# A change to a kernel

A Trainium2 kernel in raw Bass. Each change is traced through the code before it is run; then its result is given, and at the end why.

## The inputs

From the reference program:

~~~python
kernel_name = 'mk_adj_preln_d1_adj_512_8aa2f9'
_drawn_inputs = setup_inputs
def setup_inputs(seed: int = 0):
    np.random.seed(seed)
    _w = jnp.asarray
    def _rec_inputs():
        import jax
        import jax.numpy as jnp
        _gk = jax.random.key(seed)
        x = -0.0002928 + 1 * jax.random.normal(jax.random.fold_in(_gk, 1), (64, 256, 512), jnp.float32)
        _a = jax.random.bernoulli(jax.random.fold_in(_gk, 2), 0.015625, (64, 256, 256))
        _a = jnp.logical_or(_a, jnp.swapaxes(_a, -1, -2))
        _a = jnp.logical_or(_a, jnp.eye(256, dtype=bool))
        adj = _a
        return x, adj
    x, adj = _rec_inputs()
    def _L0_gnn_setup():
        import jax, jax.numpy as jnp
        import numpy as np
        HEAD_NUM = 8
        THRESHOLD = 0.1
        NEG = -10000000000.0
        COS_EPS = 1e-08
        B, S, D = (8, 1024, 512)
        D_OUT = 512
        key = jax.random.key(seed)
        ks = jax.random.split(key, 12)
        embs = jax.random.normal(ks[0], (B, S, D), dtype=jnp.float32)
        lengths = jax.random.randint(ks[1], (B,), S // 2, S + 1)
        pad = jnp.arange(S)[None, :] >= lengths[:, None]
        score_mask = pad[:, :, None] | pad[:, None, :]
        sc = 1.0 / np.sqrt(D)
        mk = lambda k, shp: jax.random.normal(k, shp, dtype=jnp.float32) * sc
        return {'embs': embs, 'score_mask': score_mask, 'map_w': mk(ks[2], (D, D)), 'map_b': jnp.zeros((D,), jnp.float32), 'q_w': mk(ks[3], (D, D)), 'q_b': jnp.zeros((D,), jnp.float32), 'k_w': mk(ks[4], (D, D)), 'k_b': jnp.zeros((D,), jnp.float32), 'gcn_map_w': mk(ks[5], (D_OUT, D)), 'gcn_map_b': jnp.zeros((D_OUT,), jnp.float32), 'gcn_W': jax.random.normal(ks[6], (D_OUT // HEAD_NUM, D_OUT // HEAD_NUM), dtype=jnp.float32) * (1.0 / np.sqrt(D_OUT // HEAD_NUM))}
    _L0_gnn_all = _L0_gnn_setup()
    _L0_gnn_in = {k: v for k, v in _L0_gnn_all.items() if k in ('map_w', 'map_b', 'q_w', 'q_b', 'k_w', 'k_b', 'gcn_map_w', 'gcn_map_b', 'gcn_W', )}
    del _L0_gnn_all
    return {
        "x": x,
        "adj": adj,
        "L0_gnn_map_w": _L0_gnn_in["map_w"],
        "L0_gnn_map_b": _L0_gnn_in["map_b"],
        "L0_gnn_q_w": _L0_gnn_in["q_w"],
        "L0_gnn_q_b": _L0_gnn_in["q_b"],
        "L0_gnn_k_w": _L0_gnn_in["k_w"],
        "L0_gnn_k_b": _L0_gnn_in["k_b"],
        "L0_gnn_gcn_map_w": _L0_gnn_in["gcn_map_w"],
        "L0_gnn_gcn_map_b": _L0_gnn_in["gcn_map_b"],
        "L0_gnn_gcn_W": _L0_gnn_in["gcn_W"],
    }
def setup_inputs(seed=0):
    import zlib
    import numpy as np
    out = dict(_drawn_inputs(seed))
    spreads = {'L0_gnn_map_b': (0.0, 0.8),
     'L0_gnn_q_b': (0.0, 0.8),
     'L0_gnn_k_b': (0.0, 0.8),
     'L0_gnn_gcn_map_b': (0.0, 0.1)}
    factors = {'L0_gnn_map_w': 6.816, 'L0_gnn_q_w': 8.0, 'L0_gnn_k_w': 8.0}
    for name, (base, spread) in spreads.items():
        noise = np.random.default_rng([zlib.crc32(name.encode()), seed]).standard_normal(out[name].shape)
        drawn = base * np.exp(spread * noise) if base else spread * noise
        out[name] = jnp.asarray(drawn.astype(out[name].dtype))
    for name, factor in factors.items():
        out[name] = (out[name] * factor).astype(out[name].dtype)
    return out
~~~

## The kernel

This version passes the check below. Parts that the changes do not touch are left out, as marked.

~~~python
from contextlib import ExitStack
import concourse.bass as bass
from concourse import mybir
ALU = mybir.AluOpType
ACT = mybir.ActivationFunctionType
F32 = mybir.dt.float32
F16 = mybir.dt.float16
I32 = mybir.dt.int32
U8 = mybir.dt.uint8
P = 128
HEADS = 8
BIG = 3.0e38
NEG = -1.0e10
THRESHOLD = 0.1
LN_EPS = 1e-5
COS_EPS = 1e-8
U_H = 2.0**6
U_W = 2.0**6
U_M = 2.0**3
U_QK = 2.0**1
U_V = 2.0**5
U_N = 2.0**8
U_A = 2.0**15
SQ = 2.0**-12
SCORE = 1.0 / (8.0 * U_QK * U_QK)
RSQRT_MAGIC = float(0x5F3759DF - 0x400000)
class Batch:
    def __init__(self, j, c):
        self.j, self.c, self.parity = j, c, c % 2
    def count(self, per, k=0):
        return self.j * (2 * per) + (self.c * per + k)
    def of_parity(self, k):
        return self.j * 16 + (self.c // 2 + k) * 16
    def __add__(self, d):
        return Batch(self.j, self.c + d)
def wait(engine, semaphore, value):
    if isinstance(value, int) and value <= 0:
        return
    engine.wait_ge(semaphore, value)
def gnn_layer(nc, x, adj, wm_t, bm, wq_t, bq, wk_t, bk, wg, bg, gw_t, out):
    NB, S, D = x.shape
    T = S // P
    KC = D // P
    DK = D // HEADS
    VW = DK + 1
    G = 2
    CG = KC // G
# ... lines 48 to 51 left out
    with ExitStack() as ctx:
        def sb(name, shape, dt):
            return ctx.enter_context(nc.sbuf_tensor(name, shape, dt))
        def sem(name):
            return ctx.enter_context(nc.semaphore(name))
# ... lines 57 to 81 left out
        h_halves = sb("h_halves", [P, T, 2, D], F16)
        ht = sb("ht", [P, T, 2 * KC, P], F16)
        m32 = sb("m32", [P, KC, S], F32)
        m_hi = sb("m_hi", [P, KC, S], F16)
# ... lines 86 to 99 left out
        n_pairs = sb("n_pairs", [P, KC, 2, 2, S], F16)
        v32 = sb("v32", [P, T, D], F32)
        wg_sb = [qk32[n][:, :, :].rearrange("p k s -> p (k s)").rearrange("p (c f) -> p c f", f=D) for n in "kq"]
        v_hi = [sb(f"v_hi{i}", [P, T, HEADS, VW], F16) for i in range(2)]
# ... lines 104 to 107 left out
        neg_max = [sb(f"neg_max{i}", [P, T], F32) for i in range(2)]
        expo = [sb(f"expo{i}", [P, T, S], F32) for i in range(2)]
        attn = [sb(f"attn{i}", [P, T, S], F32) for i in range(2)]
        at_halves = [sb(f"at_halves{i}", [P, T, 2, S], F16) for i in range(2)]
        at_t = [sb(f"at_t{i}", [P, T, 2, T, P], F16) for i in range(4)]
        z_sum = [sb(f"z_sum{i}", [P, T, HEADS], F32) for i in range(2)]
        o_sb = [sb(f"o_sb{i}", [P, T, HEADS, VW], F32) for i in range(2)]
        den = sb("den", [P, T, HEADS], F32)
        z_unit = sb("z_unit", [P, T, HEADS], F32)
        rden = sb("rden", [P, T, HEADS], F32)
        r_row = sb("r_row", [P, T, HEADS], F32)
        y = [sb(f"y{i}", [P, T, D], F32) for i in range(2)]
        ps_proj = [ctx.enter_context(nc.psum_tensor(f"ps_proj{i}", [P, D], F32)) for i in range(2)]
        ps_s = [ctx.enter_context(nc.psum_tensor(f"ps_s{i}", [P, T, S], F32)) for i in range(2)]
        ps_c = [ctx.enter_context(nc.psum_tensor(f"ps_c{i}", [P, T, S], F32)) for i in range(2)]
        ps_bias = ctx.enter_context(nc.psum_tensor("ps_bias", [P, D], F32))
        ps_o = ctx.enter_context(nc.psum_tensor("ps_o", [P, D], F32))
        ps_o_head = ps_o[:, 0:T * VW].rearrange("p (t w) -> p t w", t=T)
        ps_ss = ps_o[:, 256:256 + T * HEADS].rearrange("p (t h) -> p t h", t=T)
        wts_loaded = {n: sem(f"wts_loaded_{n}") for n in ("m", "q", "k", "g", "b")}
        consts_steps = sem("consts_steps")
        gw_cleared = sem("gw_cleared")
        wv_made = sem("wv_made")
        w_hi_made = sem("w_hi_made")
        w_lo_made = sem("w_lo_made")
        bias_made = sem("bias_made")
        bias_v_made = sem("bias_v_made")
        v_cols_set = sem("v_cols_set")
        x_loaded = [sem(f"x_loaded{i}") for i in range(2)]
        adj_loaded = [sem(f"adj_loaded{i}") for i in range(2)]
# ... lines 138 to 144 left out
        h_hi_made = sem("h_hi_made")
        h_lo_made = sem("h_lo_made")
        h_turned = sem("h_turned")
        m_ready = sem("m_ready")
        m32_made = sem("m32_made")
        m_hi_made = sem("m_hi_made")
        m_lo_made = sem("m_lo_made")
# ... lines 152 to 158 left out
        rn_ready = sem("rn_ready")
        n32_made = sem("n32_made")
        n_hi_made = sem("n_hi_made")
        n_hi_again = sem("n_hi_again")
        n_lo_made = sem("n_lo_made")
        v_ready = sem("v_ready")
        v32_made = sem("v32_made")
        v_hi_made = sem("v_hi_made")
        v_lo_made = sem("v_lo_made")
        qk_ready = {n: sem(f"{n}_ready") for n in "qk"}
        qk32_made = {n: sem(f"{n}32_made") for n in "qk"}
        qk_hi_made = {n: sem(f"{n}_hi_made") for n in "qk"}
        qk_lo_made = {n: sem(f"{n}_lo_made") for n in "qk"}
# ... lines 172 to 177 left out
        exp_made = sem("exp_made")
        c_ready = sem("c_ready")
        attn_made = sem("attn_made")
        at_hi_made = sem("at_hi_made")
        at_lo_made = sem("at_lo_made")
        at_turned = [sem(f"at_turned{i}") for i in range(2)]
        o_ready = sem("o_ready")
        o_copied = sem("o_copied")
        fin_step = sem("fin_step")
        y_scaled = sem("y_scaled")
        y_made = sem("y_made")
        folded = [bank[:, :, :].rearrange("p t s -> p (t s)") for bank in ps_s + ps_c]
        folded_bias = ps_bias[:, :]
        block = ctx.enter_context(nc.Block())
        def pipeline(engine, step, before, after):
            before()
            step(Batch(0, -1), attend=False, project=True, norm=True, finish=False)
            step(Batch(0, 0), attend=True, project=True, norm=True, finish=False)
            step(Batch(0, 1), attend=True, project=True, norm=True, finish=True)
            step(Batch(0, 2), attend=True, project=True, norm=True, finish=True)
            with engine.Fori(0, (NB - 6) // 2) as j:
                step(Batch(j, 3), attend=True, project=True, norm=True, finish=True)
                step(Batch(j, 4), attend=True, project=True, norm=True, finish=True)
            step(Batch(0, NB - 3), attend=True, project=True, norm=True, finish=True)
            step(Batch(0, NB - 2), attend=True, project=True, norm=False, finish=True)
            step(Batch(0, NB - 1), attend=True, project=False, norm=False, finish=True)
            after()
        @block.sync
        def _(sp):
            def load(b):
                sp.dma_start(x_in[b.parity][:, :, :], x_v[b.count(1)]).then_inc(x_loaded[b.parity], 16)
                sp.dma_start(adj_in[b.parity][:, :, :], adj_v[b.count(1)]).then_inc(adj_loaded[b.parity], 16)
            def keep_x(b):
                sp.dma_start(x_res[b.parity][:, :, :], x_in[b.parity][:, :, :]).then_inc(x_kept[b.parity], 16)
            def store(b):
                sp.dma_start(out_v[b.count(1)], y[b.parity][:, :, :]).then_inc(y_stored[b.parity], 16)
            def turn_h():
                sp.dma_start_transpose(ht[:, :, :, :].rearrange("p t k s -> p (t k) s"),
                                       h_halves[:, :, :, :].rearrange("p t f d -> p (t f d)")).then_inc(h_turned, 16)
            def turn_attn(b, h):
                wait(sp, at_lo_made, b.count(8, h + 1))
                sp.wait_ge(gw_cleared, 1)
                sp.dma_start_transpose(at_t[h % 4][:, :, :, :, :].rearrange("p t f u s -> p (t f u) s"),
                                       at_halves[h % 2][:, :, :, :].rearrange("p t f s -> p (t f s)")).then_inc(at_turned[h % 2], 16)
            def before():
                load(Batch(0, 0))
                sp.dma_start(stage[0][:, :, :], wm_t.rearrange("(k p) f -> p k f", p=P)).then_inc(wts_loaded["m"], 16)
                for n, src in (("m", bm), ("q", bq), ("k", bk)):
                    sp.dma_start(bias_raw[n][:, :], src).then_inc(wts_loaded["b"], 16)
                sp.dma_start(bg_raw[:, :], bg).then_inc(wts_loaded["b"], 16)
                sp.wait_ge(gw_cleared, 1)
                for e in range(2):
                    block = slice(e * DK, (e + 1) * DK)
                    sp.dma_start(gw_twice[block, block], gw_t).then_inc(wts_loaded["g"], 16)
                for i in range(2):
                    rows = slice(i * CG * P, (i + 1) * CG * P)
                    sp.dma_start(wg_sb[i], wg[rows, :].rearrange("(c p) k -> p c k", p=P)).then_inc(wts_loaded["g"], 16)
                sp.wait_ge(h_lo_made, T)
                turn_h()
                sp.dma_start(stage[1][:, :, :], wk_t.rearrange("(k p) f -> p k f", p=P)).then_inc(wts_loaded["k"], 16)
                sp.wait_ge(w_lo_made, 1)
                sp.dma_start(stage[0][:, :, :], wq_t.rearrange("(k p) f -> p k f", p=P)).then_inc(wts_loaded["q"], 16)
            def stack_q(g, e):
                chunks = slice(CG * g, CG * (g + 1))
                for half in range(2):
                    sp.dma_start(q_left[half * DK:(half + 1) * DK, chunks, e, :],
                                 halves["q"][e * DK:(e + 1) * DK, chunks, half, :]).then_inc(q_stacked[g][e], 16)
            def stack_k(g, e):
                chunks = slice(CG * g, CG * (g + 1))
                for rows in (slice(0, DK), slice(DK, P)):
                    sp.dma_start(k_right[rows, chunks, e, :, :],
                                 halves["k"][e * DK:(e + 1) * DK, chunks, :, :]).then_inc(k_stacked[g][e], 16)
            def stack_n(n, g, e):
                chunks = slice(CG * g, CG * (g + 1))
                for half, made in enumerate((n_lo_made, n_hi_again)):
                    if e == 0:
                        wait(sp, made, n.count(2, g + 1))
                    sp.dma_start(n_pairs[half * DK:(half + 1) * DK, chunks, e, :, :],
                                 halves["n"][e * DK:(e + 1) * DK, chunks, half:half + 2, :]).then_inc(n_stacked[g][e], 16)
            def step(b, attend, project, norm, finish):
                n, n2, o = b + 1, b + 2, b + (-1)
                for h in range(HEADS):
                    if norm and h == 6:
                        wait(sp, h_lo_made, n2.count(2, 2))
                        sp.wait_ge(gw_cleared, 1)
                        turn_h()
                    if attend:
                        turn_attn(b, h)
                    if h == 0 and attend:
                        stack_n(b, 1, 1)
                    if h in (1, 2) and attend:
                        if h == 1:
                            wait(sp, qk_lo_made["k"], b.count(2, 2))
                        stack_k(1, h - 1)
                        if h == 1:
                            wait(sp, qk_lo_made["q"], b.count(2, 2))
                        stack_q(1, h - 1)
                    if h == 1 and norm:
                        if attend:
                            wait(sp, mask_made, n.count(1, 1))
                        load(n2)
                    if project and h == 4:
                        wait(sp, qk_lo_made["k"], n.count(2, 1))
                        for e in range(2):
                            stack_k(0, e)
                    if project and h == 5:
                        wait(sp, qk_lo_made["q"], n.count(2, 1))
                        for e in range(2):
                            stack_q(0, e)
                            stack_n(n, 0, e)
                    if finish and h == 7:
                        wait(sp, y_made, o.count(1, 1))
                        store(o)
                    if project and h == 7:
                        if not finish:
                            sp.wait_ge(x_loaded[n.parity], 16)
                        keep_x(n)
                    if project and h == 7:
                        stack_n(n, 1, 0)
            def after():
                last = Batch(0, NB - 1)
                wait(sp, y_made, last.count(1, 1))
                store(last)
# ... lines 301 to 304 left out
        def _(pe):
            def three_passes(dst, st_hi, st_lo, mv_hi, mv_lo, start, stop):
                nc.tensor.matmul(dst, st_hi, mv_hi, start=start, stop=False)
                nc.tensor.matmul(dst, st_hi, mv_lo, start=False, stop=False)
                return nc.tensor.matmul(dst, st_lo, mv_hi, start=False, stop=stop)
            def ht_half(half, k):
                return ht[:, :, half * KC + k, :]
            def m_half(half, k):
                return (m_hi, m_lo)[half][:, k, :].rearrange("p (t s) -> p t s", t=T)
            def project_rows(n_w, src, bank, g, half):
                c = CG * g + half
                cols = slice(c * P, (c + 1) * P)
                for k in range(KC):
                    mm = three_passes(bank[:, half * S:(half + 1) * S].rearrange("p (t s) -> p t s", t=T),
                                      w_hi[n_w][:, k, cols], w_lo[n_w][:, k, cols],
                                      src(0, k), src(1, k), k == 0, k == KC - 1)
                return mm
            def piece_m(n, g, half):
                if half == 0 and g == 0:
                    wait(pe, h_turned, n.count(16, 16))
                    wait(pe, qk32_made["q"], n.count(2, 0))
                if half == 0 and g == 1:
                    wait(pe, n32_made, n.count(2, 0))
                mm = project_rows("m", ht_half, ps_proj[g], g, half)
                if half == 1:
                    mm.then_inc(m_ready, 1)
            def piece_v(n, t, half):
                if half == 0 and t == 0:
                    wait(pe, m32_made, n.count(2, 1))
                if half == 0 and t == 1:
                    wait(pe, qk32_made["q"], n.count(2, 1))
                for k in (2 * half, 2 * half + 1):
                    mm = three_passes(ps_proj[0][:, :], ht[:, t, k, :], ht[:, t, KC + k, :],
                                      w_hi["v"][:, k, :], w_lo["v"][:, k, :], k == 0, k == KC - 1)
                if half == 1:
                    mm.then_inc(v_ready, 1)
            def piece_k(n, g, half):
                if half == 0 and g == 0:
                    wait(pe, m_lo_made, n.count(2, 2))
                if half == 0 and g == 1:
                    wait(pe, v32_made, n.count(2, 2))
                mm = project_rows("k", m_half, ps_proj[1 - g], g, half)
                if half == 1:
                    mm.then_inc(qk_ready["k"], 1)
            def piece_q(n, g, half):
                if half == 0 and g == 0:
                    wait(pe, v32_made, n.count(2, 1))
                if half == 0 and g == 1:
                    wait(pe, qk32_made["k"], n.count(2, 2))
                mm = project_rows("q", m_half, ps_proj[0], g, half)
                if half == 1:
                    mm.then_inc(qk_ready["q"], 1)
            WEIGHT_SPLITS = {0: 1, 2: 3, 3: 2, 4: 4}
            PIECES = [(piece_m, 0), (piece_m, 1), (piece_v, 0), (piece_k, 0),
                      (piece_q, 0), (piece_v, 1), (piece_k, 1), (piece_q, 1)]
            def sum_squares(n, attend):
                wait(pe, sq_lo_made, n.count(2, 2))
                if attend:
                    wait(pe, o_copied, (n + (-1)).count(8, 2))
                for t in range(T):
                    for c in range(KC):
                        rows = slice(t * P, (t + 1) * P)
                        nc.tensor.matmul(ps_ss[:, t, :], sq_hi[:, c, rows], head_of[0][:, c, :], start=(c == 0), stop=False)
                        mm = nc.tensor.matmul(ps_ss[:, t, :], sq_lo[:, c, rows], head_of[1][:, c, :],
                                              start=False, stop=(c == KC - 1))
                mm.then_inc(ss_ready, 1)
            def spread_norms(n, g):
                if g == 0:
                    wait(pe, rn_wide_made, n.count(1, 1))
                    wait(pe, qk32_made["k"], n.count(2, 1))
                else:
                    wait(pe, n32_made, n.count(2, 1))
                wide = rnorm_wide[:, :, :, :].rearrange("p t h d -> p t (h d)")
                for half in range(CG):
                    c = CG * g + half
                    for t in range(T):
                        mm = nc.tensor.transpose(ps_proj[1][:, half * S + t * P:half * S + (t + 1) * P],
                                                 wide[:, t, c * P:(c + 1) * P], ident[:, :])
                mm.then_inc(rn_ready, 1)
            def gram(dst, l, r, h):
                c, e = h // 2, h % 2
                for t in range(T):
                    for half in range(2):
                        mm = nc.tensor.matmul(dst[:, t, :], l[:, c, e, t * P:(t + 1) * P], r[:, c, e, half, :],
                                              start=(half == 0), stop=(half == 1))
                return mm
            def score(b, h):
                if h % 4 < 2:
                    wait(pe, q_stacked[h // 4][h % 2], b.count(32, 32))
                    wait(pe, k_stacked[h // 4][h % 2], b.count(32, 32))
                wait(pe, masked, b.count(8, h - 1))
                gram(ps_s[h % 2], q_left, k_right, h).then_inc(s_ready, 1)
            def cosine(b, h):
                if h % 4 < 2:
                    wait(pe, n_stacked[h // 4][h % 2], b.count(32, 32))
                wait(pe, attn_made, b.count(8, h - 1))
                gram(ps_c[h % 2], n_pairs[:, :, :, 0, :], n_pairs, h).then_inc(c_ready, 1)
            def weigh_values(b, h, ss_in_bank):
                a = b.parity
                if h == 0:
                    wait(pe, v_lo_made, b.count(2, 2))
                wait(pe, at_turned[h % 2], b.count(64, 16 * (h // 2 + 1)))
                wait(pe, o_copied, b.count(8, h))
                if ss_in_bank:
                    wait(pe, ss_prep, (b + 1).count(2, 1))
                for t in range(T):
                    for u in range(T):
                        mm = three_passes(ps_o_head[:, t, :], at_t[h % 4][:, t, 0, u, :], at_t[h % 4][:, t, 1, u, :],
                                          v_hi[a][:, u, h, :], v_lo[a][:, u, h, :], u == 0, u == T - 1)
                mm.then_inc(o_ready, 1)
            def before():
                pe.wait_ge(consts_steps, 4)
                pe.wait_ge(bias_made, 4)
            def fold_values():
                pe.wait_ge(wts_loaded["g"], 64)
                for k in range(KC):
                    for c in range(KC):
                        mm = nc.tensor.matmul(folded[k][:, c * P:(c + 1) * P], wg_sb[c // CG][:, c % CG, k * P:(k + 1) * P],
                                              gw_twice[:, :], start=True, stop=True)
                    mm.then_inc(wv_made, 1)
                for c in range(KC):
                    mm = nc.tensor.matmul(folded_bias[:, c * P:(c + 1) * P], bg_raw[:, c:c + 1].to_broadcast([P, P]),
                                          gw_twice[:, :], start=True, stop=True)
                mm.then_inc(wv_made, 1)
            def step(b, attend, project, norm, finish):
                n, n2, first = b + 1, b + 2, not attend
                for h in range(HEADS):
                    following = (b, h + 1) if h + 1 < HEADS else (n, 0)
                    fill_bank = attend if h + 1 < HEADS else project
                    if fill_bank:
                        score(*following)
                    if project and h == 3:
                        sum_squares(n, attend)
                    piece, g = PIECES[h]
                    if first and h == 1:
                        fold_values()
                    if first and h in WEIGHT_SPLITS:
                        pe.wait_ge(w_lo_made, WEIGHT_SPLITS[h])
                    if h == 0 and fill_bank:
                        cosine(*following)
                    if project:
                        piece(n, g, 0)
                    if h > 0 and fill_bank:
                        cosine(*following)
                    if project:
                        piece(n, g, 1)
                    if project and h == 5:
                        spread_norms(n, 1)
                    if attend and h > 0:
                        weigh_values(b, h - 1, project and h == 3)
                    if finish and h == 0:
                        weigh_values(b + (-1), HEADS - 1, False)
                    if project and h == 4:
                        spread_norms(n, 0)
            pipeline(pe, step, before, lambda: weigh_values(Batch(0, NB - 1), HEADS - 1, False))
        @block.scalar
        def _(act):
            UQ = U_QK / (U_M * U_W)
            def add_bias(n, name, scale, g, ready, dst, made):
                bank = ps_proj[{"m": g, "k": 1 - g, "q": 0}[name]]
                wait(act, ready, n.count(2, g + 1))
                for half in range(CG):
                    c = CG * g + half
                    ins = nc.scalar.activation(dst[:, c, :], bank[:, half * S:(half + 1) * S], ACT.Identity,
                                               bias=bias[name][:, c:c + 1], scale=scale)
                ins.then_inc(made, 1)
            def normalise(b, t):
                wait(act, ln_step, b.count(14, 14))
                if t == 0:
                    wait(act, h_lo_made, b.count(2, 0))
                nc.scalar.activation(h32[:, t, :], x_in[b.parity][:, t, :], ACT.Relu, bias=shift[:, t:t + 1],
                                     scale=rstd[:, t:t + 1]).then_inc(h_made, 1)
            def split_h(b, t):
                wait(act, h_made, b.count(2, t + 1))
                wait(act, h_turned, b.count(16, 0))
                nc.scalar.activation(h_halves[:, t, 0, :], h32[:, t, :], ACT.Copy).then_inc(h_hi_made, 1)
            def split_v(n, t):
                wait(act, v32_made, n.count(2, t + 1))
                wait(act, o_ready, n.count(8, -8))
                nc.scalar.activation(v_hi[n.parity][:, t, :, 0:DK], v32[:, t, :].rearrange("p (h d) -> p h d", d=DK),
                                     ACT.Copy).then_inc(v_hi_made, 1)
            def widen_norms(n):
                wait(act, rn_step, n.count(13, 13))
                nc.scalar.activation(rnorm_wide[:, :, :, :].rearrange("p t h d -> p (t h) d"),
                                     rnorm[:, :, :].rearrange("p t h -> p (t h)").unsqueeze(2).to_broadcast([P, T * HEADS, DK]),
                                     ACT.Copy).then_inc(rn_wide_made, 1)
            def n_hi_twice(n, g):
                wait(act, n32_made, n.count(2, g + 1))
                chunks = slice(CG * g, CG * (g + 1))
                nc.scalar.activation(halves["n"][:, chunks, 2, :], qk32["n"][:, chunks, :], ACT.Copy).then_inc(n_hi_again, 1)
            def exponentials(b, h):
                wait(act, masked, b.count(8, h + 1))
                wait(act, attn_made, b.count(8, h - 1))
                for t in range(T):
                    ins = nc.scalar.activation(expo[h % 2][:, t, :], scores[h % 2][:, t, :], ACT.Exp,
                                               bias=neg_max[h % 2][:, t:t + 1], scale=-1.0,
                                               accum_out=z_sum[b.parity][:, t, h:h + 1])
                ins.then_inc(exp_made, 1)
            def split_at(b, h):
                wait(act, attn_made, b.count(8, h + 1))
                wait(act, at_turned[h % 2], b.count(64, 16 * (h // 2)))
                wait(act, o_ready, b.count(8, h - 3))
                nc.scalar.activation(at_halves[h % 2][:, :, 0, :], attn[h % 2][:, :, :], ACT.Copy, scale=U_A).then_inc(at_hi_made, 1)
            def copy_o(b, h):
                wait(act, o_ready, b.count(8, h + 1))
                if h == 0:
                    wait(act, y_made, b.count(1, -1))
                nc.scalar.activation(o_sb[b.parity][:, :, h, :], ps_o_head, ACT.Relu).then_inc(o_copied, 1)
            def weight_hi(name, staging):
                act.wait_ge(wts_loaded[name], 16)
                nc.scalar.activation(w_hi[name][:, :, :], staging[:, :, :], ACT.Copy, scale=U_W).then_inc(w_hi_made, 1)
            def value_weight_hi():
                for k in range(KC):
                    act.wait_ge(wv_made, k + 1)
                    nc.scalar.activation(w_hi["v"][:, k, :], folded[k], ACT.Copy, scale=U_W).then_inc(w_hi_made, 1)
            def squares_hi(n, g):
                wait(act, m32_made, n.count(2, g + 1))
                chunks = slice(CG * g, CG * (g + 1))
                nc.scalar.activation(sq_hi[:, chunks, :], m32[:, chunks, :], ACT.Square, scale=SQ**0.5).then_inc(sq_hi_made, 1)
            def before():
                weight_hi("m", stage[0])
                for t in range(T):
                    normalise(Batch(0, 0), t)
                for t in range(T):
                    split_h(Batch(0, 0), t)
            def step(b, attend, project, norm, finish):
                n, n2, first = b + 1, b + 2, not attend
                for h in range(HEADS):
                    following = (b, h + 1) if h + 1 < HEADS else (n, 0)
                    if first and h == 0:
                        weight_hi("k", stage[1])
                    if first and h == 2:
                        value_weight_hi()
                    if first and h == 3:
                        weight_hi("q", stage[0])
                    if h == 0 and attend:
                        add_bias(b, "q", UQ, 1, qk_ready["q"], qk32["q"], qk32_made["q"])
                    if project and h in (1, 2):
                        if h == 1:
                            wait(act, n32_made, n.count(2, 0))
                        add_bias(n, "m", U_M / (U_H * U_W), h - 1, m_ready, m32, m32_made)
                    if project and h in (4, 7):
                        add_bias(n, "k", UQ, h // 7, qk_ready["k"], qk32["k"], qk32_made["k"])
                    if project and h == 5:
                        add_bias(n, "q", UQ, 0, qk_ready["q"], qk32["q"], qk32_made["q"])
                    if attend:
                        split_at(b, h)
                    if project and h in (1, 2):
                        squares_hi(n, h - 1)
                    if h < 2 and finish:
                        copy_o(b + (-1), HEADS - 2 + h)
                    if h >= 2 and attend:
                        copy_o(b, h - 2)
                    if project and h == 4:
                        widen_norms(n)
                    if norm and h == 5:
                        for t in range(T):
                            normalise(n2, t)
                    if attend if h + 1 < HEADS else project:
                        exponentials(*following)
                    if project and h in (3, 6):
                        split_v(n, h // 6)
                    if project and h in (5, 7):
                        n_hi_twice(n, h // 7)
                    if norm and h == 5:
                        for t in range(T):
                            split_h(n2, t)
            def after():
                for h in (HEADS - 2, HEADS - 1):
                    copy_o(Batch(0, NB - 1), h)
            pipeline(act, step, before, after)
        @block.vector
        def _(dve):
            heads = dve.alloc_register("heads_waited_for")
            stats_count = dve.alloc_register("stats_waited_for")
            dve.reg_mov(heads, Batch(0, 3).count(8, 2))
            dve.reg_mov(stats_count, Batch(0, 5).count(2, 2))
            def layer_norm(b):
                wait(dve, x_loaded[b.parity], b.of_parity(1))
                for t in range(T):
                    nc.vector.bn_stats(stats[:, t, :], x_in[b.parity][:, t, :]).then_inc(stats_made, 1)
                if isinstance(b.j, int):
                    dve.wait_ge(stats_made, b.count(2, 2))
# ... lines 588 to 590 left out
                for t in range(T):
                    ins = nc.vector.bn_aggr(mean_var[:, t, :], stats[:, t, :])
                ins.then_inc(meanvar_made, 1)
                wait(dve, meanvar_made, b.count(1, 1))
                nc.vector.tensor_scalar(half_var[:, :], mean_var[:, :, 1], 0.5, 0.5 * LN_EPS, ALU.mult,
                                        ALU.add).then_inc(ln_prep, 1)
                nc.vector.tensor_scalar(neg_mean[:, :], mean_var[:, :, 0], -1.0, None, ALU.mult).then_inc(ln_prep, 1)
                wait(dve, ln_prep, b.count(3, 1))
                nc.vector.tensor_scalar(ln_y[:, :].bitcast(I32), half_var[:, :].bitcast(I32), -0.5, RSQRT_MAGIC,
                                        ALU.mult, ALU.add).then_inc(ln_prep, 1)
            def split_h(b, t):
                wait(dve, h_hi_made, b.count(2, t + 1))
                nc.vector.tensor_tensor(h_halves[:, t, 1, :], h32[:, t, :], h_halves[:, t, 0, :],
                                        ALU.subtract).then_inc(h_lo_made, 1)
            def half_of(src, g):
                return src[:, CG * g:CG * (g + 1), :]
            def split_m_hi(n, g):
                wait(dve, m32_made, n.count(2, g + 1))
                if g == 0:
                    wait(dve, qk_ready["k"], n.count(2, 0))
                nc.vector.tensor_copy(half_of(m_hi, g), half_of(m32, g)).then_inc(m_hi_made, 1)
            def split_qk(n, name, g):
                high, low = half_of(halves[name], g)[:, :, 0, :], half_of(halves[name], g)[:, :, 1, :]
                wait(dve, qk32_made[name], n.count(2, g + 1))
                nc.vector.tensor_copy(high, half_of(qk32[name], g)).then_inc(qk_hi_made[name], 1)
                wait(dve, qk_hi_made[name], n.count(2, g + 1))
                nc.vector.tensor_tensor(low, half_of(qk32[name], g), high, ALU.subtract).then_inc(qk_lo_made[name], 1)
            def v_bias(n, t):
                wait(dve, v_ready, n.count(2, t + 1))
                wait(dve, v_lo_made, n.count(2, 0))
                nc.vector.scalar_tensor_tensor(out=v32[:, t, :], in0=ps_proj[0][:, :], scalar=U_V / (U_H * U_W),
                                               in1=bias_v[:, :], op0=ALU.mult, op1=ALU.add).then_inc(v32_made, 1)
            def squares_out(n):
                wait(dve, ss_ready, n.count(1, 1))
                wait(dve, rn_step, n.count(13, 0))
                nc.vector.tensor_scalar(half_ss[:, :, :], ps_ss, 0.5, 0.5 * SQ * (COS_EPS * U_M)**2, ALU.mult,
                                        ALU.max).then_inc(ss_prep, 1)
                wait(dve, ss_prep, n.count(2, 1))
                nc.vector.tensor_scalar(rn_y[:, :, :].bitcast(I32), half_ss[:, :, :].bitcast(I32), -0.5, RSQRT_MAGIC,
                                        ALU.mult, ALU.add).then_inc(ss_prep, 1)
            def unit_vectors(n, g):
                wait(dve, rn_ready, n.count(2, g + 1))
                wait(dve, n_lo_made, n.count(2, g))
                nc.vector.tensor_tensor(half_of(qk32["n"], g), half_of(m32, g),
                                        ps_proj[1][:, :].rearrange("p (c s) -> p c s", c=CG), ALU.mult).then_inc(n32_made, 1)
                wait(dve, n32_made, n.count(2, g + 1))
                nc.vector.tensor_copy(half_of(halves["n"], g)[:, :, 0, :], half_of(qk32["n"], g)).then_inc(n_hi_made, 1)
            def mask_scores(b, h):
                if h == 0:
# ... lines 640 to 646 left out
                for t in range(T):
                    ins = nc.vector.tensor_tensor_reduce(scores[h % 2][:, t, :], ps_s[h % 2][:, t, :],
                                                         fill[b.parity][:, t, :], -SCORE, BIG, ALU.add, ALU.min,
                                                         neg_max[h % 2][:, t:t + 1])
                ins.then_inc(masked, 1)
            def threshold(b, h):
                wait(dve, exp_made, b.count(8, h + 1))
                wait(dve, c_ready, b.count(8, h + 1))
                wait(dve, at_lo_made, b.count(8, h - 1))
                nc.vector.scalar_tensor_tensor(out=attn[h % 2][:, :, :], in0=ps_c[h % 2][:, :, :],
                                               scalar=THRESHOLD * U_N * U_N, in1=expo[h % 2][:, :, :],
                                               op0=ALU.is_gt, op1=ALU.mult).then_inc(attn_made, 1)
            def split_at(b, h):
                wait(dve, at_hi_made, b.count(8, h + 1))
                nc.vector.scalar_tensor_tensor(out=at_halves[h % 2][:, :, 1, :], in0=attn[h % 2][:, :, :], scalar=U_A,
                                               in1=at_halves[h % 2][:, :, 0, :], op0=ALU.mult, op1=ALU.subtract)\
                    .then_inc(at_lo_made, 1)
            def row_factors(b):
                a = b.parity
                wait(dve, o_copied, b.count(8, 8))
                wait(dve, y_scaled, b.count(1, 0))
                nc.vector.tensor_scalar(z_unit[:, :, :], z_sum[a][:, :, :], U_A, None, ALU.mult).then_inc(fin_step, 1)
                wait(dve, fin_step, b.count(5, 1))
                for t in range(T):
# ... lines 671 to 673 left out
                wait(dve, fin_step, b.count(5, 2))
                nc.vector.reciprocal(rden[:, :, :], den[:, :, :]).then_inc(fin_step, 1)
                wait(dve, fin_step, b.count(5, 3))
                for t in range(T):
# ... lines 678 to 684 left out
            def weight_lo(name, staging, splits):
                dve.wait_ge(w_hi_made, splits)
                nc.vector.scalar_tensor_tensor(out=w_lo[name][:, :, :], in0=staging[:, :, :], scalar=U_W,
                                               in1=w_hi[name][:, :, :], op0=ALU.mult, op1=ALU.subtract).then_inc(w_lo_made, 1)
            def value_weight_lo():
# ... lines 690 to 694 left out
                dve.wait_ge(wv_made, KC + 1)
                nc.vector.tensor_scalar(bias_v[:, :], folded_bias, U_V, None, ALU.mult).then_inc(bias_v_made, 1)
                dve.wait_ge(bias_v_made, 1)
            def before():
                layer_norm(Batch(0, 0))
                dve.wait_ge(consts_steps, 2)
                for half, one in enumerate((1.0, SQ)):
                    for c in range(KC):
                        ins = nc.vector.memset(head_of[half][DK:P, c, 2 * c + 1:2 * c + 2], one)
                ins.then_inc(bias_made, 1)
                dve.wait_ge(wts_loaded["b"], 64)
                for name, unit in (("m", U_M), ("q", U_QK), ("k", U_QK)):
                    nc.vector.tensor_scalar(bias[name][:, :], bias_raw[name][:, :], unit, None, ALU.mult).then_inc(bias_made, 1)
                weight_lo("m", stage[0], 1)
                for t in range(T):
                    split_h(Batch(0, 0), t)
            def step(b, attend, project, norm, finish):
                n, n2, first = b + 1, b + 2, not attend
                for h in range(HEADS):
                    following = (b, h + 1) if h + 1 < HEADS else (n, 0)
                    fill_bank = attend if h + 1 < HEADS else project
                    if first and h == 0:
                        weight_lo("k", stage[1], 2)
                    if first and h == 2:
                        value_weight_lo()
                    if project and h == 2:
                        squares_lo(n, 0)
                    if project and h in (3, 6):
                        v_bias(n, h // 6)
                    if project and h == 5:
                        unit_vectors(n, 0)
                    if fill_bank:
                        mask_scores(*following)
                    if project and h in (1, 2):
                        split_m_hi(n, h - 1)
                    if norm and h == 6:
                        for t in range(T):
                            split_h(n2, t)
                    if project and h == 3:
                        squares_out(n)
                    if attend:
                        split_at(b, h)
                    if attend and h == 0:
                        split_qk(b, "q", 1)
                    if first and h == 3:
                        weight_lo("q", stage[0], 3 + KC)
                    if project and h in (4, 7):
                        split_qk(n, "k", h // 7)
                    if project and h == 5:
                        split_qk(n, "q", 0)
                    if fill_bank:
                        threshold(*following)
                    if project and h == 6:
                        unit_vectors(n, 1)
                    if project and h == 2:
                        squares_lo(n, 1)
                    if finish and h == 2:
                        row_factors(b + (-1))
                    if norm and h == 3:
                        layer_norm(n2)
            pipeline(dve, step, before, lambda: row_factors(Batch(0, NB - 1)))
        @block.gpsimd
        def _(pool):
# ... lines 758 to 768 left out
                def const(c):
                    return c[:, 0:1].to_broadcast([P, shape[1]]) if len(shape) == 2 else c[:, 0:1].to_broadcast([P, shape[1]])
# ... lines 771 to 776 left out
            def keep_rows(n):
                a = n.parity
                nc.gpsimd.tensor_scalar(keep[a][:, :], adj_in[a][:, :, 0], -1.0, 1.0, ALU.mult, ALU.add)
# ... lines 780 to 787 left out
            def half_of(src, g):
                return src[:, CG * g:CG * (g + 1), :]
            def split_m(n, g):
                wait(pool, m32_made, n.count(2, g + 1))
                wait(pool, sq_lo_made, n.count(2, g))
                nc.gpsimd.tensor_tensor(half_of(m_sq, g), half_of(m32, g), half_of(m32, g), ALU.mult).then_inc(m_sq_made, 1)
# ... lines 794 to 801 left out
            def split_v(n, t):
                wait(pool, v_hi_made, n.count(2, t + 1))
                nc.gpsimd.tensor_tensor(v_lo[n.parity][:, t, :, 0:DK], v32[:, t, :].rearrange("p (h d) -> p h d", d=DK),
                                        v_hi[n.parity][:, t, :, 0:DK], ALU.subtract).then_inc(v_lo_made, 1)
# ... lines 806 to 811 left out
            def split_n(n, g):
                wait(pool, n_hi_made, n.count(2, g + 1))
                nc.gpsimd.tensor_tensor(half_of(halves["n"], g)[:, :, 1, :], half_of(qk32["n"], g),
                                        half_of(halves["n"], g)[:, :, 0, :], ALU.subtract).then_inc(n_lo_made, 1)
# ... lines 816 to 828 left out
            def before():
                nc.gpsimd.memset(ident[:, :], 0.0).then_inc(consts_steps, 1)
                for half in range(2):
                    ins = nc.gpsimd.memset(head_of[half][:, :, :], 0.0)
                ins.then_inc(consts_steps, 1)
                nc.gpsimd.memset(gw_twice[:, :], 0.0).then_inc(gw_cleared, 1)
                nc.gpsimd.memset(c_three_halves[:, :], 1.5)
                nc.gpsimd.memset(c_unit_h[:, :], U_H)
                nc.gpsimd.memset(c_unit_n[:, :], U_N * SQ**0.5)
                for i in range(2):
                    nc.gpsimd.memset(v_hi[i][:, :, :, DK:VW], 1.0)
                    ins = nc.gpsimd.memset(v_lo[i][:, :, :, DK:VW], 0.0)
                ins.then_inc(v_cols_set, 1)
                pool.wait_ge(consts_steps, 2)
                nc.gpsimd.affine_select(out=ident[:, :], in_=ident[:, :], compare_op=ALU.not_equal, fill=1.0, base=0,
                                        pattern=[[-1, P]], channel_multiplier=1).then_inc(consts_steps, 1)
                for half, one in enumerate((1.0, SQ)):
                    for c in range(KC):
                        ins = nc.gpsimd.memset(head_of[half][0:DK, c, 2 * c:2 * c + 1], one)
                ins.then_inc(consts_steps, 1)
                pool.wait_ge(consts_steps, 4)
                pool.wait_ge(v_cols_set, 1)
                layer_norm(Batch(0, 0))
            def step(b, attend, project, norm, finish):
                n, n2, first = b + 1, b + 2, not attend
                for h in range(HEADS):
                    if project and h == 0:
                        if attend:
                            wait(pool, x_kept[b.parity], b.of_parity(1))
                        masks(n)
                    if project and h in (1, 2):
                        split_m(n, h - 1)
                    if project and h == 3:
                        norms(n)
                        split_v(n, 0)
                    if finish and h == 2:
                        scale_rows(b + (-1))
                    if project and h in (5, 7):
                        split_n(n, h // 7)
                    if project and h == 5:
                        keep_rows(n)
                    if finish and h == 5:
                        add_residual(b + (-1))
                    if norm and h == 4:
                        layer_norm(n2)
                    if project and h == 6:
                        split_v(n, 1)
            def after():
                scale_rows(Batch(0, NB - 1))
                add_residual(Batch(0, NB - 1))
            pipeline(pool, step, before, after)
def kernel(x, adj, L0_gnn_map_w, L0_gnn_map_b, L0_gnn_q_w, L0_gnn_q_b, L0_gnn_k_w, L0_gnn_k_b,
# ... lines 881 to 899 left out
    args = [nc.dram_tensor(name, a.shape, mybir.dt.from_np(a.dtype), kind="ExternalInput").ap()
            for name, a in arrays.items()]
    result = nc.dram_tensor("result", arrays["in_x"].shape, F32, kind="ExternalOutput").ap()
# ... lines 903 to 906 left out
~~~

## The check

Each version is built for the chip and then run in the instruction-level simulator with its race detector on. The run must end, and the outputs must be finite and agree with the reference within bounds. A version can fail by a data race, a semaphore race, a deadlock, NaN or inf, wrong values, a read of memory that it has not written, or a refusal by the build. The simulator fills memory that was never written with NaN and refuses most reads of bytes that still belong to an earlier tile.

## Change 1, to the kernel above

~~~diff
--- before.py
+++ after.py
@@ -117,11 +117,11 @@
         rden = sb("rden", [P, T, HEADS], F32)
         r_row = sb("r_row", [P, T, HEADS], F32)
         y = [sb(f"y{i}", [P, T, D], F32) for i in range(2)]
-        ps_proj = [ctx.enter_context(nc.psum_tensor(f"ps_proj{i}", [P, D], F32)) for i in range(2)]
+        ps_proj = [ctx.enter_context(nc.psum_tensor(f"ps_proj{i}", [P, D], F32)) for i in range(3)]
         ps_s = [ctx.enter_context(nc.psum_tensor(f"ps_s{i}", [P, T, S], F32)) for i in range(2)]
         ps_c = [ctx.enter_context(nc.psum_tensor(f"ps_c{i}", [P, T, S], F32)) for i in range(2)]
-        ps_bias = ctx.enter_context(nc.psum_tensor("ps_bias", [P, D], F32))
         ps_o = ctx.enter_context(nc.psum_tensor("ps_o", [P, D], F32))
+        BANK = {"m": (2, 1), "v": (0, 2), "k": (2, 0), "q": (0, 1)}
         ps_o_head = ps_o[:, 0:T * VW].rearrange("p (t w) -> p t w", t=T)
         ps_ss = ps_o[:, 256:256 + T * HEADS].rearrange("p (t h) -> p t h", t=T)
         wts_loaded = {n: sem(f"wts_loaded_{n}") for n in ("m", "q", "k", "g", "b")}
@@ -187,7 +187,7 @@
         y_scaled = sem("y_scaled")
         y_made = sem("y_made")
         folded = [bank[:, :, :].rearrange("p t s -> p (t s)") for bank in ps_s + ps_c]
-        folded_bias = ps_bias[:, :]
+        folded_bias = ps_proj[0][:, :]
         block = ctx.enter_context(nc.Block())
         def pipeline(engine, step, before, after):
             before()
@@ -257,10 +257,6 @@
             def step(b, attend, project, norm, finish):
                 n, n2, o = b + 1, b + 2, b + (-1)
                 for h in range(HEADS):
-                    if norm and h == 6:
-                        wait(sp, h_lo_made, n2.count(2, 2))
-                        sp.wait_ge(gw_cleared, 1)
-                        turn_h()
                     if attend:
                         turn_attn(b, h)
                     if h == 0 and attend:
@@ -285,6 +281,10 @@
                         for e in range(2):
                             stack_q(0, e)
                             stack_n(n, 0, e)
+                    if norm and h == 6:
+                        wait(sp, h_lo_made, n2.count(2, 2))
+                        sp.wait_ge(gw_cleared, 1)
+                        turn_h()
                     if finish and h == 7:
                         wait(sp, y_made, o.count(1, 1))
                         store(o)
@@ -322,19 +322,17 @@
             def piece_m(n, g, half):
                 if half == 0 and g == 0:
                     wait(pe, h_turned, n.count(16, 16))
+                    wait(pe, v32_made, n.count(2, 0))
+                if half == 0 and g == 1:
                     wait(pe, qk32_made["q"], n.count(2, 0))
-                if half == 0 and g == 1:
-                    wait(pe, n32_made, n.count(2, 0))
-                mm = project_rows("m", ht_half, ps_proj[g], g, half)
+                mm = project_rows("m", ht_half, ps_proj[BANK["m"][g]], g, half)
                 if half == 1:
                     mm.then_inc(m_ready, 1)
             def piece_v(n, t, half):
-                if half == 0 and t == 0:
-                    wait(pe, m32_made, n.count(2, 1))
-                if half == 0 and t == 1:
-                    wait(pe, qk32_made["q"], n.count(2, 1))
+                if half == 0:
+                    wait(pe, qk32_made["k"], n.count(2, t))
                 for k in (2 * half, 2 * half + 1):
-                    mm = three_passes(ps_proj[0][:, :], ht[:, t, k, :], ht[:, t, KC + k, :],
+                    mm = three_passes(ps_proj[BANK["v"][t]][:, :], ht[:, t, k, :], ht[:, t, KC + k, :],
                                       w_hi["v"][:, k, :], w_lo["v"][:, k, :], k == 0, k == KC - 1)
                 if half == 1:
                     mm.then_inc(v_ready, 1)
@@ -342,18 +340,20 @@
                 if half == 0 and g == 0:
                     wait(pe, m_lo_made, n.count(2, 2))
                 if half == 0 and g == 1:
-                    wait(pe, v32_made, n.count(2, 2))
-                mm = project_rows("k", m_half, ps_proj[1 - g], g, half)
+                    wait(pe, qk32_made["q"], n.count(2, 1))
+                mm = project_rows("k", m_half, ps_proj[BANK["k"][g]], g, half)
                 if half == 1:
                     mm.then_inc(qk_ready["k"], 1)
             def piece_q(n, g, half):
                 if half == 0 and g == 0:
                     wait(pe, v32_made, n.count(2, 1))
                 if half == 0 and g == 1:
-                    wait(pe, qk32_made["k"], n.count(2, 2))
-                mm = project_rows("q", m_half, ps_proj[0], g, half)
+                    wait(pe, n32_made, n.count(2, 2))
+                mm = project_rows("q", m_half, ps_proj[BANK["q"][g]], g, half)
                 if half == 1:
                     mm.then_inc(qk_ready["q"], 1)
+            PIECES = [(piece_m, 0), (piece_m, 1), (piece_v, 0), (piece_k, 0),
+                      (piece_q, 0), (piece_v, 1), (piece_k, 1), (piece_q, 1)]
             WEIGHT_SPLITS = {0: 1, 2: 3, 3: 2, 4: 4}
             PIECES = [(piece_m, 0), (piece_m, 1), (piece_v, 0), (piece_k, 0),
                       (piece_q, 0), (piece_v, 1), (piece_k, 1), (piece_q, 1)]
@@ -371,7 +371,7 @@
             def spread_norms(n, g):
                 if g == 0:
                     wait(pe, rn_wide_made, n.count(1, 1))
-                    wait(pe, qk32_made["k"], n.count(2, 1))
+                    wait(pe, m32_made, n.count(2, 2))
                 else:
                     wait(pe, n32_made, n.count(2, 1))
                 wide = rnorm_wide[:, :, :, :].rearrange("p t h d -> p t (h d)")
@@ -440,6 +440,8 @@
                         fold_values()
                     if first and h in WEIGHT_SPLITS:
                         pe.wait_ge(w_lo_made, WEIGHT_SPLITS[h])
+                        if h == 2:
+                            pe.wait_ge(bias_v_made, 1)
                     if h == 0 and fill_bank:
                         cosine(*following)
                     if project:
@@ -461,7 +463,7 @@
         def _(act):
             UQ = U_QK / (U_M * U_W)
             def add_bias(n, name, scale, g, ready, dst, made):
-                bank = ps_proj[{"m": g, "k": 1 - g, "q": 0}[name]]
+                bank = ps_proj[BANK[name][g]]
                 wait(act, ready, n.count(2, g + 1))
                 for half in range(CG):
                     c = CG * g + half
@@ -557,15 +559,15 @@
                         copy_o(b, h - 2)
                     if project and h == 4:
                         widen_norms(n)
-                    if norm and h == 5:
-                        for t in range(T):
-                            normalise(n2, t)
                     if attend if h + 1 < HEADS else project:
                         exponentials(*following)
                     if project and h in (3, 6):
                         split_v(n, h // 6)
                     if project and h in (5, 7):
                         n_hi_twice(n, h // 7)
+                    if norm and h == 5:
+                        for t in range(T):
+                            normalise(n2, t)
                     if norm and h == 5:
                         for t in range(T):
                             split_h(n2, t)
@@ -618,7 +620,7 @@
             def v_bias(n, t):
                 wait(dve, v_ready, n.count(2, t + 1))
                 wait(dve, v_lo_made, n.count(2, 0))
-                nc.vector.scalar_tensor_tensor(out=v32[:, t, :], in0=ps_proj[0][:, :], scalar=U_V / (U_H * U_W),
+                nc.vector.scalar_tensor_tensor(out=v32[:, t, :], in0=ps_proj[BANK["v"][t]][:, :], scalar=U_V / (U_H * U_W),
                                                in1=bias_v[:, :], op0=ALU.mult, op1=ALU.add).then_inc(v32_made, 1)
             def squares_out(n):
                 wait(dve, ss_ready, n.count(1, 1))
~~~

### Trace

1. Hunks in order.
 - `ps_proj` grows from 2 to 3 banks, `ps_bias` goes, and `BANK` maps m:(2,1), v:(0,2), k:(2,0), q:(0,1).
 - `folded_bias` becomes `ps_proj[0]`.
 - SP: `turn_h()` at h == 6 moves from before `turn_attn(b, 6)` to after it.
 - PE: `piece_m`, `piece_v`, `piece_k` and `piece_q` get new banks and waits. `PIECES` is written twice.
 - PE: `spread_norms(n, 0)` waits on `m32_made` instead of `qk32_made["k"]`.
 - PE: in the first step, at h == 2, a wait on `bias_v_made` is added.
 - ACT: `add_bias` indexes `BANK`. `normalise(n2, t)` moves after `exponentials`, `split_v` and `n_hi_twice`.
 - DVE: `v_bias` reads `ps_proj[BANK["v"][t]]`.

2. Space and names. Each `[P, D]` or `[P, T, S]` F32 tensor is 512 × 4 = 2048 bytes, one bank. The total is 3 + 2 + 2 + 1 = 8 banks, and it was 2 + 2 + 2 + 1 + 1 = 8 before. The Trainium skill gives PSUM 8 banks of 2 KiB per partition, so it fits exactly. `BANK` is a local of `gnn_layer`, visible in every engine body. The second `PIECES` equals the first.

3. Bank timetable for one batch n, in PE program order:
 - h0 m0 → bank 2, h1 m1 → bank 1, h2 v0 → bank 0, h3 k0 → bank 2, h4 q0 → bank 0, end of h4 spread 0 → bank 1.
 - h5 v1 → bank 2, end of h5 spread 1 → bank 1, h6 k1 → bank 0, h7 q1 → bank 1.
 Readers index the same table: `add_bias` by `BANK[name][g]`, `v_bias` by `BANK["v"][t]`, `unit_vectors` by `ps_proj[1]`. Writers and readers agree.

4. Bank 2: is each overwrite held until its reader ends?
 - m0 after the previous v1: `wait(pe, v32_made, n.count(2, 0))`. For n = 0 this is 0 and skipped; for n = 3 it is 6, which is both `v_bias` of batch 2.
 - k0 after m0: only `m_lo_made, n.count(2, 2)` remains. Does that cover ACT's read? The code incrementing `m_lo_made` is partly left out; the pool's `split_m` opens with `wait(pool, m32_made, n.count(2, g + 1))`, with g = 1 needing both. Independently, `sum_squares` runs ahead of k0 at h3 and waits `sq_lo_made` 2; `squares_hi` is issued on ACT after `add_bias`. The former k0 reused m1's bank under the same wait, whose count 2 covers m0 as well.
 - v1 after k0: `wait(pe, qk32_made["k"], n.count(2, t))` with t = 1, so 2n + 1, incremented by `add_bias` k0. Held.

5. Bank 1.
 - m1 after the previous q1: `qk32_made["q"]` at 2n.
 - Spread 0 after m1: `m32_made` at 2n + 2.
 - Spread 1 after spread 0: `n32_made` at 2n + 1.
 - q1 after spread 1: `n32_made` at 2n + 2.
 All four name the exact reader of the earlier contents.

6. Bank 0.
 - v0 after the previous k1: `qk32_made["k"]` at 2n.
 - q0 after v0: `v32_made` at 2n + 1.
 - k1 after q0: `qk32_made["q"]` at 2n + 1.
 First step: `fold_values` at PE h1 writes the folded bias to bank 0, where nothing has yet been put. DVE waits `wv_made` KC + 1 = 5, reads `folded_bias`, and increments `bias_v_made`. At h2, v0 would overwrite it, but `pe.wait_ge(bias_v_made, 1)` stands before the piece. h == 2 is a key of `WEIGHT_SPLITS`, so the line runs. m0 and m1 use banks 2 and 1, so `fold_values` does not meet ACT's reads there.

7. Accumulation. v1 is split over two halves with `cosine` between; that writes `ps_c`, so no start flag touches bank 2 in between. `project_rows` runs two column groups in turn in one bank: the skill says a first matmul clears bits, not data, and the first group is finished by then. Sound.

8. Deadlock through the new waits? Middle trip, b attending.
 - v1 (PE h5) needs ACT's k0, first in ACT h4, which needs PE h3.
 - k1 (PE h6) needs ACT's q0 at the start of h5, which needs PE h4.
 - q1 (PE h7) needs `unit_vectors(n, 1)` at the end of DVE h6. That needs `rn_ready` 2 (PE h5), `n_lo_made` 1 (pool h5), `threshold(b, 7)` with `cosine(b, 7)` from PE h6 and `exponentials(b, 7)` from ACT h6, and `split_h(n2)` earlier in DVE h6.
 - ACT's `copy_o(b, 4)` in h6 needs `weigh_values(b, 4)`, which ends PE h5.
 - `weigh_values(b, 5)` in PE h6 needs `turn_attn(b, 5)`, at the head of SP h5. Before it SP's h4 waits for `qk_lo_made["k"]`, from DVE h4.
 Everything needed lies earlier; no cycle. In the first step `attend` is false, so only project edges remain. The last step has `project=False`; ACT's remaining q1 read at h0 was fed by the preceding step.

9. Does the moved `normalise` loop? ACT h5 first does `exponentials(b, 6)`, which needs DVE h5's `mask_scores`, and `n_hi_twice(n, 0)`, which needs `unit_vectors(n, 0)` at the head of DVE h5. DVE only waits for `h_hi_made` at h6. `normalise` still precedes `split_h`, which waits `h_made`. No loop.

10. Moved `turn_h`: it overwrites `ht`, read by m and v pieces. DVE h6 starts with `v_bias(n, 1)`, which waits `v_ready` 2n + 2, then runs `split_h(n2, t)`; `turn_h` waits for that `h_lo_made`. So v1 has finished reading. Could `turn_attn(b, 6)`, now earlier, overwrite `at_t[2]` under PE? ACT's `split_at(b, 6)` waits `o_ready` at 8b + 3, which is `weigh_values(b, 2)`. Both transposes stay on SP, one stream. `h_turned` is not doubly pending: ACT's `split_h(n2)` waits for the previous turn.

11. Did the removed PE waits guard SBUF?
 - `m32`: ACT itself waits `n32_made, n.count(2, 0)` at h1.
 - `m_hi`: DVE rewrites it after `m32_made`, fed by m0, which follows q1 on PE; matmuls complete in program order by the skill.
 - `n_pairs` group 1, e = 0: rewritten after `n_lo_made` 2, behind spread 1, which follows `cosine(b, 6)` in PE h5.
 - `v32`: `v_bias` keeps its own wait on `v_lo_made`.
 All remain covered.

12. Weighing. No fault appears in any rotation of the three banks. The riskiest new access is v0 overwriting the folded bias in `ps_proj[0]`, closed by `pe.wait_ge(bias_v_made, 1)`. The only edge resting partly on unseen lines is m0 to k0, where the same count served before. The forecast is a pass.

Verdict before the run: it passes the check (chance of passing: 93 in 100).

### Result

The version passed the check.

## Why change 1 passed

A near version failed with a data race:

~~~text
PsumBankConflict: PSUM bank conflict (core 0): PE WRITE(ps_proj2) and the earlier Activation READ(ps_proj2) both use PSUM bank 2, partitions 0-31, and nothing orders them: the earlier instruction is Activation instruction #8 and engine PE is only synchronized with Activation instructions through #5.
Prior Instruction I-4099 : ACT Activation out=[dt.float32@m32_set+256:[[1024, 128], [1, 256]]] in=[dt.float32@ps_proj2_set+256:[[512, 128], [1, 256]], dt.float32@bias_m_set+1:[[4, 128], [1, 1]], 0.001953125, 0] func=ActivationFunctionType.Identity  update:S[m32_made]++1
[cut]
~~~

From that version to this one:

~~~diff
--- before.py
+++ after.py
@@ -188,5 +188,5 @@
         y_made = sem("y_made")
         folded = [bank[:, :, :].rearrange("p t s -> p (t s)") for bank in ps_s + ps_c]
-        folded_bias = ps_proj[2][:, :]
+        folded_bias = ps_proj[0][:, :]
         block = ctx.enter_context(nc.Block())
         def pipeline(engine, step, before, after):
@@ -441,4 +441,6 @@
                     if first and h in WEIGHT_SPLITS:
                         pe.wait_ge(w_lo_made, WEIGHT_SPLITS[h])
+                        if h == 2:
+                            pe.wait_ge(bias_v_made, 1)
                     if h == 0 and fill_bank:
                         cosine(*following)
~~~

The case turns on which bank `fold_values` may borrow in the first step. PE runs m0 at h0 into `ps_proj[2]`, since `BANK` gives m `(2, 1)`. At h1 `fold_values` runs before m1 and waits only for `wts_loaded["g"]`; nothing there waits for ACT to have read m0.

The near version folded the bias into `ps_proj[2]`. Its message names an ACT read of `ps_proj2` with `bias_m_set+1`, output `m32_set+256` and scale 0.001953125 = 8 / (64 × 64). That is `add_bias` on the second half of m0. The PE instruction is not printed, but it must be a `folded_bias` matmul: those are PE's only writes to `ps_proj[2]` between m0 and h2, and from h2 on the wait for `w_lo_made` 3 puts PE past ACT #6, which is `weight_hi("k", stage[1])`. PE was synchronized with ACT only through #5, and the read is #8.

With `folded_bias = ps_proj[0][:, :]` the write goes to a bank no earlier matmul or reader has touched, as m0 and m1 use banks 2 and 1. The next writer is v0 at h2, whose `qk32_made["k"]` wait is 0 for n = 0. `pe.wait_ge(bias_v_made, 1)` holds it until DVE has read `folded_bias`. That a read and a write of one bank by two engines need an order comes from the message; the PSUM page of the Trainium skill states the same hazard for the chip. A run without that wait on bank 0: not run.

The trace in hindsight. The forecast was right. Step 6 decided it: bank 0 is empty at h1, m0 and m1 are elsewhere, and `bias_v_made` stands before v0.

Step 8 is false in "so only project edges remain": the first step also runs `fold_values` and has PE at h2 wait for `w_lo_made` 3 and `bias_v_made` 1, and ACT and DVE wait for `wv_made`, up to 5 on DVE. That chain has no cycle: `fold_values` precedes those readers, and nothing it needs lies behind PE's h2.

Step 4's m0 to k0 edge rested on the left-out increments of `m_lo_made` and `sq_lo_made`; the run found no conflict there in the simulator.

To carry over. When a rotation of PSUM banks is changed and a one-time setup result borrows one of them, check in the first step both the bank's last reader before the borrowing write and the wait before its next writer, because count waits of zero are skipped there.
